# Starting the final gather on runtime counts of stored real blocks, with both choices returned through one buffer

A Trainium2 kernel in raw Bass, reviewed for correctness before it was run.

## The reference

~~~python
import numpy as np
import jax
import jax.numpy as jnp
def _softmax(x, axis=-1):
    return jax.nn.softmax(x, axis=axis)
def _gelu(x):
    return jax.nn.gelu(x, approximate=True)
def _silu(x):
    return jax.nn.silu(x)
def _sigmoid(x):
    return jax.nn.sigmoid(x)
def _layernorm(x, axis=-1, eps=1e-05):
    m = jnp.mean(x, axis=axis, keepdims=True)
    v = jnp.var(x, axis=axis, keepdims=True)
    return (x - m) / jnp.sqrt(v + eps)
def _scatter_add(tgt, idx, src, axis=0):
    return tgt.at[idx].add(src)
def _segment_sum(src, seg, n):
    return jax.ops.segment_sum(src, seg, n)
kernel_name = 'mk_adaln_ffn_d1_seqx_r4_25146e'
def setup_inputs(seed: int=0):
    np.random.seed(seed)
    _w = jnp.asarray
    def _rec_inputs():
        import jax
        import jax.numpy as jnp
        _rk = jax.random.key(seed)
        x = -0.0003929 + 0.9999 * jax.random.normal(jax.random.fold_in(_rk, 1), (2, 1024, 256), jnp.float32)
        _lenS = 1024 - jax.random.randint(jax.random.fold_in(_rk, 7), (2,), 0, max(1, 1024 // 4) + 1, jnp.int32)
        _lenS2 = 1024 - jax.random.randint(jax.random.fold_in(_rk, 8), (2,), 0, max(1, 1024 // 4) + 1, jnp.int32)
        fside_Bx1x1024x16_0 = 0.00222621 + 0.99962 * jax.random.normal(jax.random.fold_in(_rk, 11), (2, 1, 256, 16), jnp.float32)
        cond_1024 = -0.00745576 + 0.997402 * jax.random.normal(jax.random.fold_in(_rk, 12), (2, 256), jnp.float32)
        return (x, fside_Bx1x1024x16_0, cond_1024)
    x, fside_Bx1x1024x16_0, cond_1024 = _rec_inputs()
    def _L0_cond_setup():
        import jax, jax.numpy as jnp
        import numpy as np
        B, F_, IN, OUT, R = (32, 128, 256, 256, 16)
        key = jax.random.key(seed)
        ks = jax.random.split(key, 6)
        x = jax.random.normal(ks[0], (B, F_, IN), dtype=jnp.float32)
        u = jax.random.normal(ks[1], (B, 1, OUT, R), dtype=jnp.float32)
        v = jax.random.normal(ks[2], (B, 1, IN, R), dtype=jnp.float32)
        b = jax.random.normal(ks[3], (B, 1, OUT), dtype=jnp.float32)
        lim = 1.0 / np.sqrt(IN)
        W = jax.random.uniform(ks[4], (OUT, IN), minval=-lim, maxval=lim, dtype=jnp.float32)
        fc_bias = jax.random.uniform(ks[5], (OUT,), minval=-lim, maxval=lim, dtype=jnp.float32)
        return {'x': x, 'u': u, 'v': v, 'b': b, 'W': W, 'fc_bias': fc_bias}
    _L0_cond_all = _L0_cond_setup()
    _L0_cond_in = {k: v for k, v in _L0_cond_all.items() if k in ('W', 'fc_bias')}
    del _L0_cond_all
    def _L0_ffn_setup():
        import jax, jax.numpy as jnp
        import numpy as np
        B, S, H = (4, 512, 256)
        E, K, INTER = (16, 2, 128)
        ALPHA, LIMIT = (1.702, 7.0)
        key = jax.random.key(seed)
        ks = jax.random.split(key, 6)
        return {'hidden_states': jax.random.normal(ks[0], (B, S, H), jnp.float32), 'router_weight': jax.random.normal(ks[1], (H, E), jnp.float32) * 0.02, 'gate_up_proj': jax.random.normal(ks[2], (E, H, 2 * INTER), jnp.float32) * 0.02, 'gate_up_proj_bias': jax.random.normal(ks[3], (E, 2 * INTER), jnp.float32) * 0.02, 'down_proj': jax.random.normal(ks[4], (E, INTER, H), jnp.float32) * 0.02, 'down_proj_bias': jax.random.normal(ks[5], (E, H), jnp.float32) * 0.02}
    _L0_ffn_all = _L0_ffn_setup()
    _L0_ffn_in = {k: v for k, v in _L0_ffn_all.items() if k in ('router_weight', 'gate_up_proj', 'gate_up_proj_bias', 'down_proj', 'down_proj_bias')}
    del _L0_ffn_all
    return {'x': x, 'fside_Bx1x1024x16_0': fside_Bx1x1024x16_0, 'cond_1024': cond_1024, 'L0_cond_W': _L0_cond_in['W'], 'L0_cond_fc_bias': _L0_cond_in['fc_bias'], 'L0_ffn_router_weight': _L0_ffn_in['router_weight'], 'L0_ffn_gate_up_proj': _L0_ffn_in['gate_up_proj'], 'L0_ffn_gate_up_proj_bias': _L0_ffn_in['gate_up_proj_bias'], 'L0_ffn_down_proj': _L0_ffn_in['down_proj'], 'L0_ffn_down_proj_bias': _L0_ffn_in['down_proj_bias']}
def reference(x, fside_Bx1x1024x16_0, cond_1024, L0_cond_W, L0_cond_fc_bias, L0_ffn_router_weight, L0_ffn_gate_up_proj, L0_ffn_gate_up_proj_bias, L0_ffn_down_proj, L0_ffn_down_proj_bias):
    import jax
    import jax.numpy as jnp
    def _L0_cond_ref(x, u, v, b, W, fc_bias):
        import jax, jax.numpy as jnp
        import numpy as np
        B, F_, IN, OUT, R = (32, 128, 256, 256, 16)
        inch = x.shape[-1]
        r = v.shape[-1]
        z1 = jnp.einsum('bfi,bir->bfr', x, v[:, 0]) / inch
        z = jnp.einsum('bfr,bor->bfo', z1, u[:, 0]) / r
        y = jnp.einsum('bfi,oi->bfo', x, W) + fc_bias + z + b
        return jax.nn.gelu(y, approximate=False)
    def _L0_ffn_ref(hidden_states, router_weight, gate_up_proj, gate_up_proj_bias, down_proj, down_proj_bias):
        import jax, jax.numpy as jnp
        import numpy as np
        B, S, H = (4, 512, 256)
        E, K, INTER = (16, 2, 128)
        ALPHA, LIMIT = (1.702, 7.0)
        b, s, h = hidden_states.shape
        x = hidden_states.reshape(-1, h)
        logits = x @ router_weight
        topk_w, topk_i = jax.lax.top_k(logits, K)
        topk_w = jax.nn.softmax(topk_w, axis=-1)
        one_hot = (topk_i[..., None] == jnp.arange(E)[None, None, :]).astype(topk_w.dtype)
        scores = jnp.einsum('tk,tke->te', topk_w, one_hot)
        gu = jnp.einsum('th,ehf->tef', x, gate_up_proj) + gate_up_proj_bias
        gate = gu[..., ::2]
        up = gu[..., 1::2]
        gate = jnp.minimum(gate, LIMIT)
        up = jnp.clip(up, -LIMIT, LIMIT)
        glu = gate * jax.nn.sigmoid(gate * ALPHA)
        act = (up + 1.0) * glu
        out = jnp.einsum('tei,eih,te->th', act, down_proj, scores)
        out = out + jnp.einsum('te,eh->th', scores, down_proj_bias)
        return out.reshape(b, s, h)
    x = x + _L0_ffn_ref(_L0_cond_ref(x, fside_Bx1x1024x16_0, fside_Bx1x1024x16_0, cond_1024[:, None, :], L0_cond_W, L0_cond_fc_bias), L0_ffn_router_weight, L0_ffn_gate_up_proj, L0_ffn_gate_up_proj_bias, L0_ffn_down_proj, L0_ffn_down_proj_bias)
    return x
_drawn_inputs = setup_inputs
def setup_inputs(seed=0):
    import zlib
    import numpy as np
    out = dict(_drawn_inputs(seed))
    spreads = {}
    factors = {'fside_Bx1x1024x16_0': 8.0,
     'L0_cond_W': 2.9,
     'L0_cond_fc_bias': 8.0,
     'L0_ffn_gate_up_proj_bias': 23.601,
     'L0_ffn_down_proj_bias': 4.153}
    for name, (base, spread) in spreads.items():
        noise = np.random.default_rng([zlib.crc32(name.encode()), seed]).standard_normal(out[name].shape)
        drawn = base * np.exp(spread * noise) if base else spread * noise
        out[name] = jnp.asarray(drawn.astype(out[name].dtype))
    for name, factor in factors.items():
        out[name] = (out[name] * factor).astype(out[name].dtype)
    return out
~~~

## The kernel before

This version passed the check below.

Parts that the change does not touch are left out, as marked.

~~~python
import math
import concourse.bass as bass
from concourse import mybir
from contextlib import ExitStack
FP32 = mybir.dt.float32
FP32R = mybir.dt.float32r
BF16 = mybir.dt.bfloat16
U32 = mybir.dt.uint32
I32 = mybir.dt.int32
ALU = mybir.AluOpType
ACT = mybir.ActivationFunctionType
AX = mybir.AxisListType
ALPHA, LIMIT = 1.702, 7.0
GLU_MAX = LIMIT / (1.0 + math.exp(-ALPHA * LIMIT))
def adaln_moe_ffn(nc, x, fside, cond, cond_w, fc_bias, router_w, gate_up, gate_up_bias, down, down_bias, out):
    P = 128
    B, S, H = x.shape
    R = fside.shape[3]
    E, _, F2 = gate_up.shape
    INTER = F2 // 2
    TOPK = 2
    T = B * S
    NT = T // P
    HC = H // P
    GT = 4
    NG = NT // GT
    GPB = NG // B
    MAX_BLOCKS = T * TOPK // P + E - 1
    PAIRS_IN_BODY = 4
    RING = 2 * PAIRS_IN_BODY
    ITERS = -(-MAX_BLOCKS // RING)
    NB = ITERS * RING
    REGION = T + P
    XROWS = E * REGION + P
    WE = 2
    WARM_START, WARM_W, WARM_GAP, WARM_BIAS, WARM_SPREAD, WARM_EXPERTS = 11, 4, 10, 16, 2, 4
    PARTS = ("hi", "lo")
    SPLIT_AT = (0, WE, 3 * WE, 5 * WE, E)
    SPLIT_AFTER = [range(SPLIT_AT[g], SPLIT_AT[g + 1], WE) for g in range(NG)]
    RW = H + 1
    SKIP = T * TOPK
# ... lines 42 to 44 left out
    xs = nc.dram_tensor("dispatched", (XROWS, RW), FP32, kind="Internal").ap()
    rs = nc.dram_tensor("pair_results", (T * TOPK, H), FP32, kind="Internal").ap()
    rs_v = rs.rearrange("(k t p) h -> p k t h", p=P, k=TOPK)
    ctx = ExitStack()
    with ctx:
        def sb(name, shape, dt=FP32):
            return ctx.enter_context(nc.sbuf_tensor(name, shape, dt))
        def sem(name):
            return ctx.enter_context(nc.semaphore(name))
# ... lines 54 to 76 left out
        iota_cnt = sb("iota_cnt", [E1, NT])
        ecol = sb("ecol", [E1, 4])
        pad = sb("pad", [P, RW])
        room = sb("room", [P, 3, 2 * 2 * INTER])
# ... lines 81 to 85 left out
        cbias = sb("cbias", [P, B, HC])
        yrow = sb("yrow", [P, NT, RW])
        lg = sb("lg", [P, NT, E])
        top = sb("top", [P, NT, 8])
        topi = sb("topi", [P, NT, 8], U32)
        mask = sb("mask", [P, GT, TOPK, E])
        multi = sb("multi", [P, GT, E1], BF16)
        gsum = sb("gsum", [P, NG, E1], BF16)
        rbase = sb("rbase", [P, GT, E])
        prod = sb("prod", [P, GT, TOPK, E])
        slot = sb("slot", [P, NT, TOPK], U32)
        ldif = sb("ldif", [P, NT])
        score = sb("score", [P, TOPK, NT])
        chosen = wT[:, :, :].rearrange("p c h -> p (c h)")[:, 0:NT * TOPK * E].rearrange(
            "p (t k e) -> p t k e", t=NT, k=TOPK)
        weff_room = weff[:, :, :, :].rearrange("p b c h -> p (b c h)")
        dense = weff_room[:, 0:NT * E].rearrange("p (t e) -> p t e", t=NT)
        dense3 = weff_room[:, NT * E:4 * NT * E].rearrange("p (t n e) -> p t n e", t=NT, n=3)
        cnt = sb("cnt", [E1, 1])
        over = sb("over", [E1, NT])
        nblk = sb("nblk", [E1, 1])
        cexc = sb("cexc", [E1, 1])
        cinc = sb("cinc", [E1, 1])
        base = sb("base", [E1, 1])
        started = sb("started", [E1, NB])
        owner = sb("owner", [E1, NB])
        rowat = sb("rowat", [E1, NB])
        rowown = sb("rowown", [E1, NB])
        table = sb("table", [1, 2, NB], I32)
        yg = sb("yg", [P, RING, RW])
        idx = sb("idx", [P, RING], U32)
        ygT = {part: sb(f"ygT_{part}", [P, 2, 2, HC, P], FP32R) for part in PARTS}
        glu, up1, act = (room[:, n, :].rearrange("p (b j f) -> p b j f", b=2, j=2) for n in range(3))
        gub = sb("gub", [P, 2, 2, F2])
        actT = {part: sb(f"actT_{part}", [P, 2, 2, P], FP32R) for part in PARTS}
        res = sb("res", [P, RING, H])
        xT = yg[:, :, :].rearrange("p a b -> p (a b)")[:, 0:2 * HC * GT * P].rearrange(
            "p (b c s) -> p b c s", b=2, c=HC)
        scoreT = [ygT[part][0:3 * E].rearrange("e a b c s -> e (a b c s)") for part in PARTS]
        yT = res[:, :, :].rearrange("p a b -> p (a b)").rearrange("p (b c s) -> p b c s", b=2, c=HC)
        def second(t):
            return yg[:, t, 0:H] if t < RING else res[:, t - RING, :]
        bank = [ctx.enter_context(nc.psum_tensor(f"bank{i}", [P, 512], FP32)) for i in range(8)]
        s_ident0 = sem("s_ident0")
        s_ident = sem("s_ident")
        s_const = sem("s_const")
        s_pad = sem("s_pad")
        s_dest = sem("s_dest")
        s_side_in = sem("s_side_in")
        s_w_in = sem("s_w_in")
        s_bias_in = sem("s_bias_in")
        s_router_in = sem("s_router_in")
        s_x = [sem(f"s_x{g}") for g in range(NG)]
        s_w = [sem(f"s_w{n}") for n in range(E // WE)]
        s_whi = sem("s_whi")
        s_wlo = sem("s_wlo")
        s_bsplit = sem("s_bsplit")
        s_db3 = sem("s_db3")
        s_ups = sem("s_ups")
        s_gub2 = sem("s_gub2")
# ... lines 146 to 162 left out
        s_yT = sem("s_yT")
        s_lg_ps = sem("s_lg_ps")
        s_lg = sem("s_lg")
        s_yn_ps = sem("s_yn_ps")
        s_yn = sem("s_yn")
        s_gsum = sem("s_gsum")
        s_multi = sem("s_multi")
        s_rank = sem("s_rank")
        s_slot = sem("s_slot")
        s_v = sem("s_v")
        s_first = [[sem(f"s_first{g}_{h}") for h in range(2)] for g in range(NG)]
        s_second = sem("s_second")
        s_cnt = sem("s_cnt")
        s_nblk = sem("s_nblk")
        s_pre = sem("s_pre")
        s_own = sem("s_own")
        s_tab_ps = sem("s_tab_ps")
        s_table = sem("s_table")
        s_yg = [sem(f"s_yg{u}") for u in range(PAIRS_IN_BODY)]
        s_ygT_ps = sem("s_ygT_ps")
        s_yhi = sem("s_yhi")
        s_ylo = sem("s_ylo")
        s_gu = sem("s_gu")
        s_glu = sem("s_glu")
        s_act = sem("s_act")
        s_actT_ps = sem("s_actT_ps")
        s_ahi = sem("s_ahi")
        s_alo = sem("s_alo")
        s_dn = sem("s_dn")
        s_res = sem("s_res")
        s_stored = [sem(f"s_stored{u}") for u in range(PAIRS_IN_BODY)]
        s_idx = sem("s_idx")
        s_up1 = sem("s_up1")
        s_back = [[sem(f"s_back{k}_{g}") for g in range(NG)] for k in range(TOPK)]
        s_score = sem("s_score")
        s_ldif = sem("s_ldif")
        s_dense = sem("s_dense")
# ... lines 200 to 202 left out
        s_db = sem("s_db")
        s_part = sem("s_part")
        s_sum = sem("s_sum")
        s_out = sem("s_out")
        xT_ps = [bank[c] for c in range(HC)]
        cond_ps = [bank[2 + c] for c in range(HC)]
        lg_ps = bank[4][:, 0:GT * E].rearrange("p (t e) -> p t e", t=GT)
        rank_ps = bank[5][:, 0:GT * E].rearrange("p (t e) -> p t e", t=GT)
        yn_ps = [bank[6 + i][:, :].rearrange("p (t h) -> p t h", t=2) for i in range(2)]
        scoreT_ps = [bank[g][0:3 * E, :] for g in range(NG)]
        db_ps = [bank[n][:, :].rearrange("p (t h) -> p t h", t=2) for n in (6, 7, 0, 1, 2, 3, 6, 7)]
        ygT_ps = [bank[i][:, :].rearrange("p (j c s) -> p j c s", j=2, c=HC) for i in range(2)]
        gu_ps = [bank[2 + i][:, :].rearrange("p (j f) -> p j f", j=2) for i in range(2)]
        actT_ps = [bank[4 + i][:, 0:2 * P].rearrange("p (j s) -> p j s", j=2) for i in range(2)]
        dn_ps = [bank[6 + i][:, :].rearrange("p (j h) -> p j h", j=2) for i in range(2)]
        block = ctx.enter_context(nc.Block())
        def need(eng, semaphore, value):
            if not isinstance(value, int) or value > 0:
                eng.wait_ge(semaphore, value)
        def table_values(engine, row, start, n, top_value):
            return nc.values_load_multi_w_load_instructions(
                table[0:1, row, bass.ds(start, n)], engines=[engine], min_val=0, max_val=top_value,
                skip_runtime_bounds_check_because="the table's rows and experts come from counts that sum to "
                                                  "the number of pairs, whatever the inputs")[1]
        halves = [[range(t, t + GT // 2) for t in (g * GT, g * GT + GT // 2)] for g in range(NG)]
        def first_choices_placed(engine, g):
            for h in range(2):
                engine.wait_ge(s_first[g][h], 16 * GT // 2)
        def xT_copies(g, c):
            return g * HC + c + (1 if g == 0 and c == 0 else 0)
        def earlier(i, u, n):
            return (i, u - n) if u >= n else (i - 1, u - n + PAIRS_IN_BODY)
        @block.sync
        def _(sp):
            sp.dma_start(fs_nat[:, :, :, :], fside.rearrange("b a (c p) r -> p (b a) c r", p=P)).then_inc(s_side_in, 16)
            sp.dma_start(w_nat[:, :, :], cond_w.rearrange("(c p) i -> p c i", p=P)).then_inc(s_w_in, 16)
            def load_x(g):
                sp.dma_start(x_sb[:, g * GT:(g + 1) * GT, :], x_v[:, g * GT:(g + 1) * GT, :]).then_inc(s_x[g], 16)
            load_x(0)
            sp.dma_start(fcb[:, :], fc_bias.rearrange("(c p) -> p c", p=P),
                         allow_slow_non_contiguous=True).then_inc(s_bias_in, 16)
            for b in range(B):
                sp.dma_start(cnd[:, b, :], cond[b, :].rearrange("(c p) -> p c", p=P),
                             allow_slow_non_contiguous=True).then_inc(s_bias_in, 16)
            load_x(1)
            sp.dma_start(rw[:, :, :], router_w.rearrange("(c p) e -> p c e", p=P)).then_inc(s_router_in, 16)
            for g in range(2, NG):
                load_x(g)
            sp.dma_start(braw[:, 0, :], gate_up_bias).then_inc(s_eb, 16)
            sp.dma_start(braw[:, 1, :], down_bias).then_inc(s_eb, 16)
            def load_weights(e):
                gu, dn = slice(e * HC * F2, (e + WE) * HC * F2), slice(e * H, (e + WE) * H)
                sp.dma_start(wgu_raw[:, gu].rearrange("p (e c f) -> p (e c) f", c=HC, f=F2),
                             gate_up[e:e + WE, :, :].rearrange("e (c p) f -> p (e c) f", p=P)
                             ).then_inc(s_w[e // WE], 16)
                sp.dma_start(wd_raw[:, dn].rearrange("p (e h) -> p e h", h=H),
                             down[e:e + WE, :, :].rearrange("e p h -> p e h")).then_inc(s_w[e // WE], 16)
            def prefill(e, n):
                sp.dma_start(xs[e * REGION:(e + n) * REGION, :].rearrange("(e r) c -> r e c", r=REGION)[0:P, :, :],
                             pad[:, :].unsqueeze(1).broadcast_to([P, n, RW])).then_inc(s_prefill, 16)
            for e in range(0, 4 * WE, WE):
                load_weights(e)
            sp.wait_ge(s_pad, 2)
            prefill(0, E // 4)
            first_choices_placed(sp, 0)
            load_weights(4 * WE)
            prefill(E // 4, E // 4)
            sp.wait_ge(s_bsplit, 2)
            for n, part in enumerate(("hi", "lo", "hi")):
                sp.dma_start(db3[n * E:(n + 1) * E, :].bitcast(FP32),
                             bsplit[part][:, 1, :].bitcast(FP32)).then_inc(s_db3, 16)
            for n, part in enumerate(PARTS):
                sp.dma_start(gub2[n * E:(n + 1) * E, :].bitcast(FP32),
                             bsplit[part][:, 0, :].bitcast(FP32)).then_inc(s_gub2, 16)
            first_choices_placed(sp, 1)
            for e in range(5 * WE, 7 * WE, WE):
                load_weights(e)
            first_choices_placed(sp, 2)
            load_weights(7 * WE)
            prefill(E // 2, E // 4)
            first_choices_placed(sp, 3)
            prefill(3 * E // 4, E // 4)
            sp.dma_start(xs[E * REGION:XROWS, :], pad[:, :]).then_inc(s_prefill, 16)
            def load_blocks(i, rows=None):
                rows = rows or table_values(mybir.EngineType.SP, 0, i * RING, RING, XROWS - P)
                for r in range(RING):
                    if r % 2 == 0:
                        need(sp, s_idx, (i - 1) * PAIRS_IN_BODY + r // 2 + 1)
                    sp.dma_start(yg[:, r, :], xs[bass.ds(rows[r], P), :]).then_inc(s_yg[r // 2], 16)
            sp.wait_ge(s_table, 1)
            rows = table_values(mybir.EngineType.SP, 0, 0, RING, XROWS - P)
            sp.wait_ge(s_prefill, 16 * 5)
            sp.wait_ge(s_second, 16 * NT)
            load_blocks(0, rows)
            with sp.Fori(1, ITERS) as i:
                load_blocks(i)
            for u in range(PAIRS_IN_BODY):
                sp.wait_ge(s_stored[u], 32 * ITERS)
            for g in range(NG):
                ts = slice(g * GT, (g + 1) * GT)
                sp.dma_start(yrow[:, ts, 0:H], rs_v[:, 0, ts, :]).then_inc(s_back[0][g], 16)
                half, h0 = (yg[:, :, 0:H], g * GT) if g < NG // 2 else (res, g * GT - RING)
                sp.dma_start(half[:, h0:h0 + GT, :], rs_v[:, 1, ts, :]).then_inc(s_back[1][g], 16)
        @block.gpsimd
        def _(pool):
            nc.gpsimd.memset(ident[:, :], 0.0).then_inc(s_ident0, 1)
            pool.wait_ge(s_ident0, 1)
            nc.gpsimd.affine_select(out=ident[:, :], in_=ident[:, :], compare_op=ALU.not_equal, fill=1.0,
                                    base=0, pattern=[[-1, P]], channel_multiplier=1).then_inc(s_ident, 1)
            nc.gpsimd.memset(pad[:, 0:H], 0.0).then_inc(s_pad, 1)
            nc.gpsimd.iota(pad[:, H:RW].bitcast(I32), pattern=[[0, 1]], base=SKIP,
                           channel_multiplier=0).then_inc(s_pad, 1)
            nc.gpsimd.memset(tri[:, :], 1.0).then_inc(s_const, 1)
            nc.gpsimd.memset(trif[:, :], 1.0).then_inc(s_const, 1)
            nc.gpsimd.memset(ones_b[:, :], 1.0).then_inc(s_const, 1)
            nc.gpsimd.memset(ones_f[:, :], 1.0).then_inc(s_const, 1)
            nc.gpsimd.memset(ecol[:, :], 0.0).then_inc(s_const, 1)
            nc.gpsimd.iota(iota_e[:, :], pattern=[[1, E]], base=0, channel_multiplier=0,
                           allow_small_or_imprecise_dtypes=True).then_inc(s_const, 1)
            nc.gpsimd.iota(ebase[:, :], pattern=[[REGION, E]], base=P, channel_multiplier=0,
                           allow_small_or_imprecise_dtypes=True).then_inc(s_const, 1)
            nc.gpsimd.iota(iota_blk[:, :], pattern=[[1, NB]], base=0, channel_multiplier=0,
                           allow_small_or_imprecise_dtypes=True).then_inc(s_const, 1)
            nc.gpsimd.iota(iota_cnt[:, :], pattern=[[P, NT]], base=0, channel_multiplier=0,
                           allow_small_or_imprecise_dtypes=True).then_inc(s_const, 1)
            pool.wait_ge(s_const, 9)
            nc.gpsimd.affine_select(out=tri[:, :], in_=tri[:, :], compare_op=ALU.is_gt, fill=0.0,
                                    base=0, pattern=[[1, P]], channel_multiplier=-1).then_inc(s_const, 1)
            nc.gpsimd.affine_select(out=trif[:, :], in_=trif[:, :], compare_op=ALU.is_gt, fill=0.0,
                                    base=0, pattern=[[1, E1]], channel_multiplier=-1).then_inc(s_const, 1)
            nc.gpsimd.iota(ecol[:, 0:1], pattern=[[0, 1]], base=0, channel_multiplier=REGION,
                           allow_small_or_imprecise_dtypes=True).then_inc(s_const, 1)
            nc.gpsimd.affine_select(out=ecol[:, 1:2], in_=ecol[:, 1:2], compare_op=ALU.is_ge, fill=float(P),
                                    base=-E, pattern=[[0, 1]], channel_multiplier=1).then_inc(s_const, 1)
            nc.gpsimd.iota(ecol[:, 2:3], pattern=[[0, 1]], base=0, channel_multiplier=1,
                           allow_small_or_imprecise_dtypes=True).then_inc(s_const, 1)
            nc.gpsimd.affine_select(out=ecol[:, 3:4], in_=ecol[:, 3:4], compare_op=ALU.is_gt, fill=float(NB),
                                    base=E, pattern=[[0, 1]], channel_multiplier=-1).then_inc(s_const, 1)
            pool.wait_ge(s_const, 15)
            nc.gpsimd.affine_select(out=ecol[:, 2:3], in_=ecol[:, 2:3], compare_op=ALU.is_gt, fill=0.0,
                                    base=E, pattern=[[0, 1]], channel_multiplier=-1).then_inc(s_const, 1)
            nc.gpsimd.iota(yrow[:, :, H].bitcast(I32), pattern=[[P, NT]], base=0,
                           channel_multiplier=1).then_inc(s_dest, 1)
            def scatter(ts, k, done):
                for t in ts:
                    nc.gpsimd.indirect_dma_start(
                        out=xs, out_offset=bass.IndirectOffsetOnAxis(ap=slot[:, t, k:k + 1], axis=0),
                        in_=yrow[:, t, :], in_offset=None).then_inc(done, 16)
            pool.wait_ge(s_dest, 1)
            for g in range(NG):
# ... lines 353 to 356 left out
                for h in range(2):
                    pool.wait_ge(s_first[g][h], 16 * GT // 2)
                    dest = yrow[:, halves[g][h].start:halves[g][h].stop, H].bitcast(I32)
                    nc.gpsimd.tensor_scalar(dest, dest, float(T), None, ALU.add).then_inc(s_dest, 1)
                    pool.wait_ge(s_dest, 2 * g + h + 2)
                    scatter(halves[g][h], 1, s_second)
# ... lines 363 to 365 left out
            def store_blocks():
                for s in range(RING):
# ... lines 368 to 371 left out
                    nc.gpsimd.indirect_dma_start(
                        out=rs, out_offset=bass.IndirectOffsetOnAxis(ap=idx[:, s:s + 1], axis=0),
                        in_=res[:, s, :], in_offset=None,
                        bounds_check=last_row, oob_is_err=False).then_inc(s_stored[s // 2], 16)
            with pool.Fori(0, ITERS):
                store_blocks()
        @block.scalar
        def _(act_e):
# ... lines 380 to 389 left out
            for g in range(NG):
# ... lines 391 to 396 left out
                for h in range(2):
                    act_e.wait_ge(s_yn_ps, 2 * g + h + 1)
                    t = g * GT + 2 * h
                    nc.scalar.activation(yrow[:, t:t + 2, 0:H], yn_ps[h], ACT.Copy).then_inc(s_yn, 1)
                if g == NG - 1:
                    act_e.wait_ge(s_ldif, 1)
                    nc.scalar.activation(score[:, 0, :], ldif[:, :], ACT.Sigmoid).then_inc(s_score, 1)
                    nc.scalar.activation(score[:, 1, :], ldif[:, :], ACT.Sigmoid, scale=-1.0).then_inc(s_score, 1)
                for e in SPLIT_AFTER[g]:
                    act_e.wait_ge(s_w[e // WE], 32)
# ... lines 407 to 431 left out
            def copy_res(i, u):
                act_e.wait_ge(s_dn, i * PAIRS_IN_BODY + u + 1)
                nc.scalar.activation(res[:, 2 * u:2 * u + 2, :], dn_ps[u % 2], ACT.Copy).then_inc(s_res, 1)
            def copy_index(i, u):
                need(act_e, s_stored[u], 32 * i)
                nc.scalar.copy(idx[:, 2 * u:2 * u + 2], yg[:, 2 * u:2 * u + 2, H].bitcast(U32)).then_inc(s_idx, 1)
            def experts(i, first=False, last=False):
                for u in range(PAIRS_IN_BODY):
# ... lines 440 to 459 left out
            for t in range(0, NT, 2):
                act_e.wait_ge(s_sum, t + 2)
                act_e.dma_start(out_v[:, t:t + 2, :], x_sb[:, t:t + 2, :]).then_inc(s_out, 16)
            act_e.wait_ge(s_out, 16 * NT // 2)
        @block.tensor
        def _(pe):
# ... lines 466 to 560 left out
                    cond_product(g + 1)
                if g + 2 < NG:
                    transpose_x(g + 2)
            pe.wait_ge(s_slot, NG)
            for g in range(NG):
                last = nc.tensor.matmul(bank[5][0:E1, 128:129], gsum[:, g, :], ones_b[:, 0:1],
                                        start=(g == 0), stop=(g == NG - 1))
            last.then_inc(s_cnt, 1)
            pe.wait_ge(s_nblk, 1)
            nc.tensor.matmul(bank[5][0:E1, 136:137], trif[:, :], nblk[:, :], start=True, stop=True).then_inc(s_pre, 1)
            pe.wait_ge(s_dense, 1)
            for t in range(NT):
                last = nc.tensor.transpose(scoreT_ps[t // GT][:, (t % GT) * P:(t % GT + 1) * P], dense3[:, t, :, :],
                                           ident[:, :])
                if t % GT == GT - 1:
                    last.then_inc(s_scoreT_ps, 1)
            pe.wait_ge(s_own, 1)
            nc.tensor.matmul(bank[5][0:1, 144:144 + NB], ones_f[:, 0:1], rowown[:, :], start=True, stop=True)
            nc.tensor.matmul(bank[5][0:1, 208:208 + NB], ecol[:, 2:3], owner[:, :],
                             start=True, stop=True).then_inc(s_tab_ps, 1)
            warm_up(WARM_BIAS, bank[4])
            pe.wait_ge(s_db3, 48)
            pe.wait_ge(s_yn, 2 * NG)
            pe.wait_ge(s_scoreT, NG)
            def spread_biases(n):
                if n >= 2:
                    pe.wait_ge(s_gu_bias, n - 1)
                    warm_up(WARM_SPREAD, bank[4 + n % 2])
                for j in range(2):
                    e = 2 * n + j
                    last = nc.tensor.matmul(bank[4 + n % 2][:, j * F2:(j + 1) * F2],
                                            sel[:, e:e + 1].broadcast_to([2 * E, P]), gub2[:, :],
                                            start=True, stop=True)
                last.then_inc(s_gu_bias_ps, 1)
            pe.wait_ge(s_gub2, 32)
            pe.wait_ge(s_sel, 1)
            pe.wait_ge(s_table, 1)
            for k in range(NT // 2):
# ... lines 599 to 602 left out
                for t in range(2 * k, 2 * k + 2):
                    last = nc.tensor.matmul(db_ps[k][:, t % 2, :],
                                            scoreT[t // RING][:, t % RING * P:(t % RING + 1) * P], db3[:, :],
                                            start=True, stop=True)
                last.then_inc(s_db_ps, 1)
            owners = table_values(mybir.EngineType.PE, 1, 0, RING, E - 1)
            pe.wait_ge(s_wlo, E // WE)
            pe.wait_ge(s_db, NT // 2 - 2)
            TERMS = (("hi", "hi"), ("hi", "lo"), ("lo", "hi"))
# ... lines 612 to 618 left out
            def gate_up_product(i, u, owners):
                pe.wait_ge(s_ylo, i * PAIRS_IN_BODY + u + 1)
                for j in range(2):
                    e = owners[j]
# ... lines 623 to 630 left out
            def transpose_act(i, u):
                pe.wait_ge(s_act, i * PAIRS_IN_BODY + u + 1)
                for j in range(2):
                    last = nc.tensor.transpose(actT_ps[u % 2][:, j, :], act[:, u % 2, j, :], ident[:, :])
                last.then_inc(s_actT_ps, 1)
            def down_product(i, u, owners):
# ... lines 637 to 645 left out
                last.then_inc(s_dn, 1)
            def experts(i, owners=None, first=False, last=False):
                end = PAIRS_IN_BODY - 1
                back = 0 if first else 4
# ... lines 650 to 674 left out
        def _(dve):
            own_steps = [0]
            def after(ins):
                own_steps[0] += 1
                ins.then_inc(s_v, 1)
                dve.wait_ge(s_v, own_steps[0])
            dve.wait_ge(s_fsT, 1)
            nc.vector.tensor_scalar(fsTs[:, :, :], fsT[:, :, :], 1.0 / (H * R), None, ALU.mult).then_inc(s_fsT, 1)
            def add_side(b):
                dve.wait_ge(s_side_ps, b + 1)
                dve.wait_ge(s_wT, 1)
                nc.vector.tensor_tensor(weff[:, b, :, :], bank[6 + b][:, :].rearrange("p (c h) -> p c h", c=HC),
                                        wT[:, :, :], ALU.add).then_inc(s_weff, 1)
            def split_biases():
                dve.wait_ge(s_eb, 32)
                ups = braw[:, 0, 1:F2:2]
                nc.vector.tensor_scalar(ups, ups, 1.0, None, ALU.add).then_inc(s_ups, 1)
                dve.wait_ge(s_ups, 1)
                nc.vector.tensor_copy(bsplit["hi"][:, :, :], braw[:, :, :]).then_inc(s_bsplit, 1)
# ... lines 694 to 696 left out
                nc.vector.tensor_tensor(sel[:, :], ident[0:2 * E, 0:E], ident[0:2 * E, E:2 * E],
                                        ALU.add).then_inc(s_sel, 1)
            def split_weights(experts):
                for e in experts:
# ... lines 701 to 712 left out
            def choose(g):
                ts = slice(g * GT, (g + 1) * GT)
                dve.wait_ge(s_lg_ps, g + 1)
                nc.vector.tensor_copy(lg[:, ts, :], lg_ps).then_inc(s_lg, 1)
                dve.wait_ge(s_lg, g + 1)
                for t in range(g * GT, (g + 1) * GT):
# ... lines 719 to 729 left out
                with nc.allow_low_precision("counts up to 8 are exact"):
                    nc.vector.tensor_reduce(gsum[:, g, :], multi[:, :, :].rearrange("p t e -> p e t"),
                                            axis=AX.X, op=ALU.add).then_inc(s_gsum, 1)
            def place(g):
                ts = slice(g * GT, (g + 1) * GT)
# ... lines 735 to 739 left out
                with nc.allow_low_precision("row numbers are integers below 2^24"):
                    nc.vector.tensor_reduce(slot[:, ts, :], prod[:, :, :, :], axis=AX.X, op=ALU.add).then_inc(s_slot, 1)
            add_side(0)
            copy_xT(0)
# ... lines 744 to 762 left out
            dve.wait_ge(s_cnt, 1)
            after(nc.vector.tensor_copy(cnt[:, :], bank[5][0:E1, 128:129]))
            after(nc.vector.tensor_scalar(over[:, :], iota_cnt[:, :], cnt[:, 0:1], None, ALU.is_lt))
            after(nc.vector.tensor_reduce(nblk[:, :], over[:, :], axis=AX.X, op=ALU.add))
            nc.vector.tensor_tensor(nblk[:, :], nblk[:, :], ecol[:, 3:4], ALU.add).then_inc(s_nblk, 1)
            every = [P, NT, TOPK, E]
            after(nc.vector.tensor_tensor(chosen[:, :, :, :], topi[:, :, 0:TOPK].unsqueeze(3).broadcast_to(every),
                                          iota_e[:, :].unsqueeze(1).unsqueeze(1).broadcast_to(every), ALU.is_equal))
            dve.wait_ge(s_score, 2)
            after(nc.vector.tensor_tensor(chosen[:, :, :, :], chosen[:, :, :, :],
                                          score[:, :, :].rearrange("p k t -> p t k").unsqueeze(3).broadcast_to(every),
                                          ALU.mult))
            after(nc.vector.tensor_tensor(dense[:, :, :], chosen[:, :, 0, :], chosen[:, :, 1, :], ALU.add))
            nc.vector.tensor_copy(dense3[:, :, 0, :].bitcast(FP32R), dense[:, :, :])
            after(nc.vector.tensor_copy(dense3[:, :, 1, :].bitcast(FP32R), dense[:, :, :]))
            nc.vector.tensor_tensor(dense3[:, :, 2, :], dense[:, :, :], dense3[:, :, 0, :],
                                    ALU.subtract).then_inc(s_dense, 1)
            late = SPLIT_AFTER[NG - 1]
            split_weights(late[0:1])
            dve.wait_ge(s_pre, 1)
            after(nc.vector.tensor_copy(cexc[:, :], bank[5][0:E1, 136:137]))
            after(nc.vector.tensor_tensor(cinc[:, :], cexc[:, :], nblk[:, :], ALU.add))
            after(nc.vector.tensor_tensor(base[:, :], cexc[:, :], ecol[:, 1:2], ALU.mult))
            after(nc.vector.tensor_tensor(base[:, :], base[:, :], cnt[:, :], ALU.add))
            after(nc.vector.tensor_tensor(base[:, :], base[:, :], ecol[:, 0:1], ALU.add))
            after(nc.vector.tensor_scalar(started[:, :], iota_blk[:, :], cexc[:, 0:1], None, ALU.is_ge))
            after(nc.vector.scalar_tensor_tensor(owner[:, :], iota_blk[:, :], cinc[:, 0:1], started[:, :],
                                                 ALU.is_lt, ALU.mult))
            after(nc.vector.tensor_scalar(rowat[:, :], iota_blk[:, :], ecol[:, 1:2], base[:, 0:1],
                                          ALU.mult, ALU.subtract))
            nc.vector.scalar_tensor_tensor(rowown[:, :], rowat[:, :], -1.0, owner[:, :],
                                           ALU.mult, ALU.mult).then_inc(s_own, 1)
            split_weights(late[1:2])
            dve.wait_ge(s_tab_ps, 1)
            after(nc.vector.tensor_copy(table[0:1, 0, :], bank[5][0:1, 144:144 + NB]))
            nc.vector.tensor_copy(table[0:1, 1, :], bank[5][0:1, 208:208 + NB]).then_inc(s_table, 1)
            split_weights(late[2:])
            for k in range(NT // 2):
                dve.wait_ge(s_db_ps, k + 1)
                xk = x_sb[:, 2 * k:2 * k + 2, :]
                nc.vector.tensor_tensor(xk, xk, db_ps[k], ALU.add).then_inc(s_db, 1)
            def y_lo(p, u):
                dve.wait_ge(s_yhi, p + 1)
                nc.vector.tensor_tensor(ygT["lo"][:, u % 2], ygT_ps[u % 2], ygT["hi"][:, u % 2].bitcast(FP32),
                                        ALU.subtract).then_inc(s_ylo, 1)
            def act_lo(p, u):
                dve.wait_ge(s_ahi, p + 1)
                nc.vector.tensor_tensor(actT["lo"][:, u % 2], actT_ps[u % 2], actT["hi"][:, u % 2].bitcast(FP32),
                                        ALU.subtract).then_inc(s_alo, 1)
            def add_bias(p, u, owners):
                dve.wait_ge(s_gu, p + 1)
                for j in range(2):
                    last = nc.vector.tensor_tensor(gub[:, u % 2, j, :], gu_ps[u % 2][:, j, :],
                                                   gu_bias[:, bass.ds(owners[j] * F2, F2)], ALU.add)
                last.then_inc(s_gub, 1)
            def activate(p, u):
# ... lines 819 to 825 left out
                nc.vector.scalar_tensor_tensor(act[:, b], glu[:, b], GLU_MAX, up1[:, b],
                                               ALU.min, ALU.mult).then_inc(s_act, 1)
            def experts(i, first=False, last=False):
                owners = table_values(mybir.EngineType.DVE, 1, i * RING, RING, E - 1)
                for u in range(PAIRS_IN_BODY):
                    p = i * PAIRS_IN_BODY + u
                    if not (last and u == PAIRS_IN_BODY - 1):
                        y_lo(p + 1, u + 1)
                    add_bias(p, u, owners[2 * u:2 * u + 2])
                    if not (first and u == 0):
                        act_lo(p - 1, u - 1)
                    activate(p, u)
            y_lo(0, 0)
            dve.wait_ge(s_gu_bias, E // 2)
            experts(0, first=True)
            with dve.Fori(1, ITERS - 1) as i:
                experts(i)
            experts(ITERS - 1, last=True)
            act_lo(ITERS * PAIRS_IN_BODY - 1, PAIRS_IN_BODY - 1)
            for g in range(NG):
                for k in range(TOPK):
                    dve.wait_ge(s_back[k][g], 16)
                    for t in range(g * GT, (g + 1) * GT):
                        r = second(t) if k else yrow[:, t, 0:H]
                        last = nc.vector.scalar_tensor_tensor(x_sb[:, t, :], r, score[:, k, t:t + 1],
                                                              x_sb[:, t, :], ALU.mult, ALU.add)
                        if k == TOPK - 1:
                            last.then_inc(s_sum, 1)
                    if k == 0:
                        last.then_inc(s_part, 1)
                        dve.wait_ge(s_part, g + 1)
_INS = ["x", "fside_Bx1x1024x16_0", "cond_1024", "L0_cond_W", "L0_cond_fc_bias", "L0_ffn_router_weight",
        "L0_ffn_gate_up_proj", "L0_ffn_gate_up_proj_bias", "L0_ffn_down_proj", "L0_ffn_down_proj_bias"]
def kernel(**inputs):
    import numpy as np
    import concourse.bacc as bacc
    from concourse.bass_utils import run_bass_kernel_spmd
    nc = bacc.Bacc("TRN2", target_bir_lowering=False, num_devices=1)
    arrays, args = {}, []
    for name in _INS:
        a = np.ascontiguousarray(inputs[name])
        arrays[f"in_{name}"] = a
        args.append(nc.dram_tensor(f"in_{name}", a.shape, mybir.dt.from_np(a.dtype), kind="ExternalInput").ap())
    shape = inputs["x"].shape
    out = nc.dram_tensor("out", shape, FP32, kind="ExternalOutput").ap()
    adaln_moe_ffn(nc, *args, out)
    r = run_bass_kernel_spmd(nc, [arrays], core_ids=[0])
    return r.results[0]["out"]
~~~

## The change

The final gather of expert results used to wait until every block had been stored, including the trailing blocks that hold no pairs. This version computes on chip how many pairs of blocks hold real rows in each ring position. It turns that into a semaphore count per position (`landed`), and SP starts reading `pair_results` once those counts are reached. First and second choices both come back through `yrow`, with `s_part` guarding the reuse, so `yg` and `res` stay free for the blank blocks still in the loop.

~~~diff
--- before.py
+++ after.py
@@ -111,8 +111,10 @@
         owner = sb("owner", [E1, NB])
         rowat = sb("rowat", [E1, NB])
         rowown = sb("rowown", [E1, NB])
         table = sb("table", [1, 2, NB], I32)
+        filled = sb("filled", [1, PAIRS_IN_BODY])
+        landed = sb("landed", [1, PAIRS_IN_BODY], I32)
         yg = sb("yg", [P, RING, RW])
         idx = sb("idx", [P, RING], U32)
         ygT = {part: sb(f"ygT_{part}", [P, 2, 2, HC, P], FP32R) for part in PARTS}
         glu, up1, act = (room[:, n, :].rearrange("p (b j f) -> p b j f", b=2, j=2) for n in range(3))
@@ -122,10 +124,8 @@
         xT = yg[:, :, :].rearrange("p a b -> p (a b)")[:, 0:2 * HC * GT * P].rearrange(
             "p (b c s) -> p b c s", b=2, c=HC)
         scoreT = [ygT[part][0:3 * E].rearrange("e a b c s -> e (a b c s)") for part in PARTS]
         yT = res[:, :, :].rearrange("p a b -> p (a b)").rearrange("p (b c s) -> p b c s", b=2, c=HC)
-        def second(t):
-            return yg[:, t, 0:H] if t < RING else res[:, t - RING, :]
         bank = [ctx.enter_context(nc.psum_tensor(f"bank{i}", [P, 512], FP32)) for i in range(8)]
         s_ident0 = sem("s_ident0")
         s_ident = sem("s_ident")
         s_const = sem("s_const")
@@ -177,8 +177,9 @@
         s_pre = sem("s_pre")
         s_own = sem("s_own")
         s_tab_ps = sem("s_tab_ps")
         s_table = sem("s_table")
+        s_landed = sem("s_landed")
         s_yg = [sem(f"s_yg{u}") for u in range(PAIRS_IN_BODY)]
         s_ygT_ps = sem("s_ygT_ps")
         s_yhi = sem("s_yhi")
         s_ylo = sem("s_ylo")
@@ -223,8 +224,13 @@
             return nc.values_load_multi_w_load_instructions(
                 table[0:1, row, bass.ds(start, n)], engines=[engine], min_val=0, max_val=top_value,
                 skip_runtime_bounds_check_because="the table's rows and experts come from counts that sum to "
                                                   "the number of pairs, whatever the inputs")[1]
+        def landed_values(engine):
+            return nc.values_load_multi_w_load_instructions(
+                landed[0:1, 0:PAIRS_IN_BODY], engines=[engine], min_val=32, max_val=32 * ITERS,
+                skip_runtime_bounds_check_because="at least T * TOPK / P blocks hold pairs and at most NB, "
+                                                  "whatever the inputs")[1]
         halves = [[range(t, t + GT // 2) for t in (g * GT, g * GT + GT // 2)] for g in range(NG)]
         def first_choices_placed(engine, g):
             for h in range(2):
                 engine.wait_ge(s_first[g][h], 16 * GT // 2)
@@ -295,15 +301,20 @@
             sp.wait_ge(s_second, 16 * NT)
             load_blocks(0, rows)
             with sp.Fori(1, ITERS) as i:
                 load_blocks(i)
+            sp.wait_ge(s_landed, 1)
+            wanted = landed_values(mybir.EngineType.SP)
+            for u in range(PAIRS_IN_BODY):
+                sp.wait_ge(s_stored[u], sp.snap(wanted[u]))
+            for k in range(TOPK):
+                for g in range(NG):
+                    if k == 1:
+                        sp.wait_ge(s_part, g + 1)
+                    ts = slice(g * GT, (g + 1) * GT)
+                    sp.dma_start(yrow[:, ts, 0:H], rs_v[:, k, ts, :]).then_inc(s_back[k][g], 16)
             for u in range(PAIRS_IN_BODY):
                 sp.wait_ge(s_stored[u], 32 * ITERS)
-            for g in range(NG):
-                ts = slice(g * GT, (g + 1) * GT)
-                sp.dma_start(yrow[:, ts, 0:H], rs_v[:, 0, ts, :]).then_inc(s_back[0][g], 16)
-                half, h0 = (yg[:, :, 0:H], g * GT) if g < NG // 2 else (res, g * GT - RING)
-                sp.dma_start(half[:, h0:h0 + GT, :], rs_v[:, 1, ts, :]).then_inc(s_back[1][g], 16)
         @block.gpsimd
         def _(pool):
             nc.gpsimd.memset(ident[:, :], 0.0).then_inc(s_ident0, 1)
             pool.wait_ge(s_ident0, 1)
@@ -575,9 +586,10 @@
                 if t % GT == GT - 1:
                     last.then_inc(s_scoreT_ps, 1)
             pe.wait_ge(s_own, 1)
             nc.tensor.matmul(bank[5][0:1, 144:144 + NB], ones_f[:, 0:1], rowown[:, :], start=True, stop=True)
-            nc.tensor.matmul(bank[5][0:1, 208:208 + NB], ecol[:, 2:3], owner[:, :],
+            nc.tensor.matmul(bank[5][0:1, 208:208 + NB], ecol[:, 2:3], owner[:, :], start=True, stop=True)
+            nc.tensor.matmul(bank[5][0:1, 272:272 + NB], ecol[:, 1:2], owner[:, :],
                              start=True, stop=True).then_inc(s_tab_ps, 1)
             warm_up(WARM_BIAS, bank[4])
             pe.wait_ge(s_db3, 48)
             pe.wait_ge(s_yn, 2 * NG)
@@ -795,8 +807,12 @@
             split_weights(late[1:2])
             dve.wait_ge(s_tab_ps, 1)
             after(nc.vector.tensor_copy(table[0:1, 0, :], bank[5][0:1, 144:144 + NB]))
             nc.vector.tensor_copy(table[0:1, 1, :], bank[5][0:1, 208:208 + NB]).then_inc(s_table, 1)
+            after(nc.vector.tensor_reduce(
+                filled[:, :], bank[5][0:1, 272:272 + NB].rearrange("p (i u s) -> p u i s", i=ITERS, s=2)[:, :, :, 0],
+                axis=AX.X, op=ALU.add))
+            nc.vector.tensor_scalar(landed[:, :], filled[:, :], 32.0 / P, None, ALU.mult).then_inc(s_landed, 1)
             split_weights(late[2:])
             for k in range(NT // 2):
                 dve.wait_ge(s_db_ps, k + 1)
                 xk = x_sb[:, 2 * k:2 * k + 2, :]
@@ -841,20 +857,20 @@
             with dve.Fori(1, ITERS - 1) as i:
                 experts(i)
             experts(ITERS - 1, last=True)
             act_lo(ITERS * PAIRS_IN_BODY - 1, PAIRS_IN_BODY - 1)
-            for g in range(NG):
-                for k in range(TOPK):
+            for k in range(TOPK):
+                for g in range(NG):
                     dve.wait_ge(s_back[k][g], 16)
+                    if k == 1:
+                        dve.wait_ge(s_part, g + 1)
                     for t in range(g * GT, (g + 1) * GT):
-                        r = second(t) if k else yrow[:, t, 0:H]
-                        last = nc.vector.scalar_tensor_tensor(x_sb[:, t, :], r, score[:, k, t:t + 1],
+                        last = nc.vector.scalar_tensor_tensor(x_sb[:, t, :], yrow[:, t, 0:H], score[:, k, t:t + 1],
                                                               x_sb[:, t, :], ALU.mult, ALU.add)
-                        if k == TOPK - 1:
+                        if k == 1:
                             last.then_inc(s_sum, 1)
                     if k == 0:
                         last.then_inc(s_part, 1)
-                        dve.wait_ge(s_part, g + 1)
 _INS = ["x", "fside_Bx1x1024x16_0", "cond_1024", "L0_cond_W", "L0_cond_fc_bias", "L0_ffn_router_weight",
         "L0_ffn_gate_up_proj", "L0_ffn_gate_up_proj_bias", "L0_ffn_down_proj", "L0_ffn_down_proj_bias"]
 def kernel(**inputs):
     import numpy as np
~~~

## The check

The check is the build for the chip, then a run in the instruction-level simulator with its race detector on. The run must end, and the outputs must be finite and agree with the reference within bounds. The ways it can end:

A. it passes
B. a data race: two accesses to the same memory (SBUF, PSUM or DRAM) that nothing orders, a PSUM bank conflict among them
C. a semaphore race: a wait that different increments can meet, or an increment or clear that is not ordered with a wait and can change what the wait sees
D. deadlock or hang: instructions wait on each other for ever, whether the build finds the cycle, the simulator stops, or the run times out
E. NaN or inf turns up in an output or on the way
F. wrong values: finite, but they differ from the reference by more than the check allows
G. a read of memory that was never written or still holds another tile's data, or an access out of bounds
H. the build refuses the kernel: no space, an operand or instruction that the hardware rules do not allow, or a check of the builder such as low-precision accumulation
I. the chip stops the program with an error

## The review, before the run

Sizes: T=2048, NT=16, E=16, NG=4, NB=48, ITERS=6, RING=8, F2=256.

**Bank 5, new columns 272:320.** PE writes them with the third table matmul, and `s_tab_ps` orders that before the DVE read. What orders the DVE read before the next PE write to bank 5?

- DVE raises `s_table` on the copy of `table[0:1, 1, :]`. Only afterwards does it issue `tensor_reduce(filled[:, :], bank[5][0:1, 272:272 + NB]...)`.
- PE waits `pe.wait_ge(s_table, 1)` and then runs the bias loop. `spread_biases(n)` writes `bank[4 + n % 2][:, j * F2:(j + 1) * F2]` for j=0 and 1. For n=1 that is bank 5, all 128 partitions, columns 0:512, which covers 272:320 on partition 0.
- Inside `spread_biases` the only back-pressure is `if n >= 2: pe.wait_ge(s_gu_bias, n - 1)`, so n=1 passes freely.
- The reduce signals `s_v`, on which only DVE is seen to wait. The following `tensor_scalar` signals `s_landed`, which only SP waits on. Neither reaches PE.
- In the old kernel `s_table` marked the last DVE read of bank 5, so that wait was enough. Now one read comes after it.

The call to `spread_biases` must be in the four omitted lines of the `NT // 2` loop. `db_ps` first repeats a bank at k=6, so an `s_db` wait before k=1 would have had no purpose there. By time, the reduce probably finishes before PE reaches n=1, since two bias and two `db` matmuls come first. That is luck, not an order. The PSUM page of the Trainium skill also treats a TensorE write and a VectorE read of one bank and quadrant as a collision. Incrementing `s_table` after the reduce, or making PE wait on `s_landed`, would close it.

**Counts.** `ecol[:, 1:2]` is 128 for real experts and 0 for row E, so the third row is 128 or 0 per block. The rearrange gives [1, 4, 6] over (u, i), taking the first block of each pair. Real blocks form a prefix, so a pair with a blank first block holds nothing. The sum times 32/128 gives 32 per real pair, matching two stores of 16. At least 32 real blocks exist, so each value is 128 to 192, inside the declared bounds. Every value is exact in fp32 and int32.

**`s_stored[u]` wait.** `copy_index` waits `32 * i` before rewriting `idx`. Stores of a later trip therefore cannot fill an earlier count. Safe.

**`rs` read beside blank stores.** Blank blocks carry SKIP=4096 and are dropped by `bounds_check`, so no row is written. Scatters to `xs` already run concurrently with each other and with the prefills in the passing version. Low risk.

**`yrow` reuse.** The old scatter reads are covered by SP's `s_second` wait. The k=1 load waits `s_part >= g + 1`, raised on the last DVE read of that group. DVE then waits `s_back[1][g]`. Safe.

**`x_sb`.** For k=1, DVE waits `s_part` before accumulating. `s_sum` rises 16 times in token order, and ACT waits `t + 2`. Safe.

**Deadlock.** SP sends k=0 for all groups before any `s_part` wait, and DVE needs only `s_back[0]` to raise it. `landed` is computed before the expert loop. No cycle.

**Build.** Two 16-byte buffers, one semaphore and a few SP registers are added. Register-valued waits already occur with loop indices. SBUF is fairly full, so a small risk remains.

**Numerics.** The same two fused adds are applied to each token in the same order.

Least trust: the read of bank 5 placed after the `s_table` increment.

A 0.11, B 0.78, C 0.02, D 0.02, E 0.01, F 0.01, G 0.01, H 0.04, I 0.00

Forecast: B.

## The result

The version failed with a data race.

~~~text
PsumBankConflict: PSUM bank conflict (core 0): PE WRITE(bank5) and the earlier DVE READ(bank5) both use PSUM bank 5, partitions 0-31, and nothing orders them: the earlier instruction is DVE instruction #114 and engine PE is only synchronized with DVE instructions through #113. Two engines may not access one 2048-byte PSUM bank within the same 32-partition quadrant at the same time, reads included and whether or not their bytes overlap (here partitions 0-0 on DVE and 0-127 on PE): the bank is one single-ported RAM per partition and the hardware does not arbitrate. On trn2 the NEFF runs to completion and NRT reports TRAINIUM_NC_ERROR_TYPE_PSUM_COLLISION (NRT_EXEC_COMPLETED_WITH_ERR, code 1004), a colliding read can return corrupted data and a colliding Activation or DVE write is mostly dropped; measured for every pairing of a PE write, an Activation read or write and a DVE read or write in one block, clean across quadrants and across banks. Order the two with a semaphore wait, or put them on different banks. (neuron-cc's scheduler fences such pairs, in a pass concourse does not run; Tile serializes the accesses to each PSUM bank.)
Prior Instruction I-2378 : DVE TensorReduce out=[dt.float32@filled_set:[[4, 1], [1, 4]]] in=[dt.float32@bank5_set+272:[[512, 1], [2, 4], [8, 6]]] op=AluOpType.add axis=AxisListType.X  update:S[s_v]++1
Current Instruction I-1073 :  PE Matmult out=[dt.float32@bank5_set:[[512, 128], [1, 256]]] in=[dt.float32r@gub2_set:[[256, 32], [1, 256]], dt.float32r@sel_set+2:[[16, 32], [0, 128]]] start_tensor_calc=True stop_tensor_calc=True tile_size=(32, 128) tile_position=(0, 0) 
~~~

## The repair

A later version passed the same check. Against the failing version:

~~~diff
--- before.py
+++ after.py
@@ -219,23 +219,18 @@
         block = ctx.enter_context(nc.Block())
         def need(eng, semaphore, value):
             if not isinstance(value, int) or value > 0:
                 eng.wait_ge(semaphore, value)
         def table_values(engine, row, start, n, top_value):
             return nc.values_load_multi_w_load_instructions(
                 table[0:1, row, bass.ds(start, n)], engines=[engine], min_val=0, max_val=top_value,
                 skip_runtime_bounds_check_because="the table's rows and experts come from counts that sum to "
                                                   "the number of pairs, whatever the inputs")[1]
-        def landed_values(engine):
-            return nc.values_load_multi_w_load_instructions(
-                landed[0:1, 0:PAIRS_IN_BODY], engines=[engine], min_val=32, max_val=32 * ITERS,
-                skip_runtime_bounds_check_because="at least T * TOPK / P blocks hold pairs and at most NB, "
-                                                  "whatever the inputs")[1]
         halves = [[range(t, t + GT // 2) for t in (g * GT, g * GT + GT // 2)] for g in range(NG)]
         def first_choices_placed(engine, g):
             for h in range(2):
                 engine.wait_ge(s_first[g][h], 16 * GT // 2)
         def xT_copies(g, c):
             return g * HC + c + (1 if g == 0 and c == 0 else 0)
         def earlier(i, u, n):
             return (i, u - n) if u >= n else (i - 1, u - n + PAIRS_IN_BODY)
         @block.sync
@@ -297,21 +292,22 @@
                     sp.dma_start(yg[:, r, :], xs[bass.ds(rows[r], P), :]).then_inc(s_yg[r // 2], 16)
             sp.wait_ge(s_table, 1)
             rows = table_values(mybir.EngineType.SP, 0, 0, RING, XROWS - P)
             sp.wait_ge(s_prefill, 16 * 5)
             sp.wait_ge(s_second, 16 * NT)
             load_blocks(0, rows)
             with sp.Fori(1, ITERS) as i:
                 load_blocks(i)
             sp.wait_ge(s_landed, 1)
-            wanted = landed_values(mybir.EngineType.SP)
+            wanted = [sp.value_load(landed[0:1, u:u + 1], min_val=32, max_val=32 * ITERS)
+                      for u in range(PAIRS_IN_BODY)]
             for u in range(PAIRS_IN_BODY):
-                sp.wait_ge(s_stored[u], sp.snap(wanted[u]))
+                sp.wait_ge(s_stored[u], wanted[u])
             for k in range(TOPK):
                 for g in range(NG):
                     if k == 1:
                         sp.wait_ge(s_part, g + 1)
                     ts = slice(g * GT, (g + 1) * GT)
                     sp.dma_start(yrow[:, ts, 0:H], rs_v[:, k, ts, :]).then_inc(s_back[k][g], 16)
             for u in range(PAIRS_IN_BODY):
                 sp.wait_ge(s_stored[u], 32 * ITERS)
         @block.gpsimd
@@ -800,23 +796,23 @@
             after(nc.vector.tensor_scalar(started[:, :], iota_blk[:, :], cexc[:, 0:1], None, ALU.is_ge))
             after(nc.vector.scalar_tensor_tensor(owner[:, :], iota_blk[:, :], cinc[:, 0:1], started[:, :],
                                                  ALU.is_lt, ALU.mult))
             after(nc.vector.tensor_scalar(rowat[:, :], iota_blk[:, :], ecol[:, 1:2], base[:, 0:1],
                                           ALU.mult, ALU.subtract))
             nc.vector.scalar_tensor_tensor(rowown[:, :], rowat[:, :], -1.0, owner[:, :],
                                            ALU.mult, ALU.mult).then_inc(s_own, 1)
             split_weights(late[1:2])
             dve.wait_ge(s_tab_ps, 1)
+            nc.vector.tensor_reduce(
+                filled[:, :], bank[5][0:1, 272:272 + NB].rearrange("p (i u s) -> p u i s", i=ITERS, s=2)[:, :, :, 0],
+                axis=AX.X, op=ALU.add)
             after(nc.vector.tensor_copy(table[0:1, 0, :], bank[5][0:1, 144:144 + NB]))
             nc.vector.tensor_copy(table[0:1, 1, :], bank[5][0:1, 208:208 + NB]).then_inc(s_table, 1)
-            after(nc.vector.tensor_reduce(
-                filled[:, :], bank[5][0:1, 272:272 + NB].rearrange("p (i u s) -> p u i s", i=ITERS, s=2)[:, :, :, 0],
-                axis=AX.X, op=ALU.add))
             nc.vector.tensor_scalar(landed[:, :], filled[:, :], 32.0 / P, None, ALU.mult).then_inc(s_landed, 1)
             split_weights(late[2:])
             for k in range(NT // 2):
                 dve.wait_ge(s_db_ps, k + 1)
                 xk = x_sb[:, 2 * k:2 * k + 2, :]
                 nc.vector.tensor_tensor(xk, xk, db_ps[k], ALU.add).then_inc(s_db, 1)
             def y_lo(p, u):
                 dve.wait_ge(s_yhi, p + 1)
                 nc.vector.tensor_tensor(ygT["lo"][:, u % 2], ygT_ps[u % 2], ygT["hi"][:, u % 2].bitcast(FP32),
~~~

## Which parts matter

Each of these was run through the same check:

- only the part of the repair at lines 306 to 308 (from `wanted = landed_values(mybir.EngineType.SP)`) of the failing version: failed with a data race, as before
- the repair without its part at lines 228 to 232 (from `def landed_values(engine):`) of the failing version: passed the check
- the repair without its part at lines 809 to 813 (from `after(nc.vector.tensor_copy(table[0:1, 0, :], bank[5][0:1, 144:144 + N`) of the failing version: failed with a data race, as before

## Why

**The fault.** The change adds a third table matmul into bank 5, columns 272:320. It also adds a DVE read of those columns:

`after(nc.vector.tensor_reduce(` … `bank[5][0:1, 272:272 + NB]`…

That read stands directly after the instruction that raises `s_table`:

`nc.vector.tensor_copy(table[0:1, 1, :], bank[5][0:1, 208:208 + NB]).then_inc(s_table, 1)`

PE has no other visible signal from DVE for the end of the table work. It runs `pe.wait_ge(s_table, 1)` and then enters the bias loop. Before the change, `s_table` sat on the last DVE read of bank 5 in the table section, so one wait covered them all. After the change, one read comes later than the signal.

The reduce itself signals only `s_v`, on which DVE is seen to wait. The `tensor_scalar` behind it signals `s_landed`, on which SP waits. Neither reaches PE.

**How the message comes about.** The earlier instruction is the `TensorReduce`, DVE #114, reading `bank5_set+272`. PE is synchronized with DVE only through #113. The copy with `s_table` stands immediately before the reduce in code order, so it fits #113.

The current instruction is a matmul into bank 5 with `sel_set+2`. In `spread_biases`, `sel[:, e:e + 1]` with `e = 2 * n + j` gives e=2, hence n=1 and j=0, and `bank[4 + n % 2]` is bank 5. The guard `if n >= 2:` does not apply to n=1, so nothing holds this call back from the reduce.

This matmul writes columns 0:256, which do not overlap 272:320. The conflict is over the bank and partitions 0-31, not the bytes.

**The repair.** The part at 809 to 813 moves the reduce above both table copies. The copy that raises `s_table` is then the last of the three DVE reads of bank 5 in the table section, and DVE runs its queue in order. The existing PE wait therefore covers them.

This cures the fault by adding a real order. The reduce loses its `after`, but two copies and one `s_v` wait now lie between it and the `tensor_scalar` that reads `filled`. The `s_v` count stays consistent, because `own_steps` counts only the calls made.

What the runs show:
- The repair without 809 to 813 failed with the same kind of race.
- Lines 306 to 308 alone (`sp.value_load` in place of `landed_values` and `sp.snap`) also failed as before.
- Keeping the helper at 228 to 232 passed, so its removal is tidying.

**What is not settled.** The reordering without lines 306 to 308 was not run. The first failure may have hidden trouble in the register loads, so those lines could be needed for some later step or be pure style. Making PE wait on `s_landed` before the bias loop would also order the two accesses (not run).

## On a chip

Yes, if the two accesses overlap in time: the PSUM page of the Trainium skill says a TensorE write and a VectorE read in one bank and quadrant raise a collision error, the run ends with status 1004, and the read can return wrong data. By the code, a wrong `filled` would give SP wrong counts in `landed`, so it could read `pair_results` too early or wait for a count that never comes. Whether the two overlap on a given run is not shown.

## The review in hindsight

The review was right, and the cause it named is the one the tool reported. The deciding step was to ask "What orders the DVE read before the next PE write to bank 5?" and then list who waits on each signal after the read: `s_table` too early, `s_v` on DVE, `s_landed` on SP. It also saw that the guard `if n >= 2:` lets n=1 through, which is the call the tool flagged.

The review also noted, correctly, that the two matmuls of n=1 together cover columns 272:320. The flagged one, j=0, writes columns 0:256 and overlaps none of them. The bank rule alone was enough, and the review did cite it.

Its first suggested cure, raising `s_table` after the reduce, is the order that the passing repair gives.

## What to carry to other kernels

When a change adds a read of a PSUM bank, find the semaphore that hands the bank to its next writer and check that the new read stands before that increment. A read placed after it is not ordered by that semaphore, even in the very next instruction. Judge the conflict by bank and 32-partition quadrant, since disjoint columns do not help. Follow the writer's loop to its first visit to that bank, because back-pressure that starts at a later trip does not guard the first visit.
